# A change to a kernel

A Trainium2 kernel in Tile for eight cores. Each change is traced through the code before it is run; then its result is given, and at the end why.

## The inputs

From the reference program:

~~~python
kernel_name = 'mk_vit_tower_d1_tok_img768_r4_b78b77'
~~~

The reference program's inputs, by name, type and shape, before any split over the cores:

~~~text
x: bfloat16 [64, 12, 224, 224]
L0_tok_channel_weights: bfloat16 [12, 192]
L0_attn_Wqkv_w: bfloat16 [192, 576]
L0_attn_Wqkv_b: bfloat16 [576]
L0_attn_sel_w: bfloat16 [192, 2]
L0_attn_sel_b: bfloat16 [2]
L0_attn_out_w: bfloat16 [192, 192]
L0_attn_out_b: bfloat16 [192]
L0_attn_temperature: bfloat16 [1]
L0_ffn_in_weight: bfloat16 [768, 192]
L0_ffn_in_bias: bfloat16 [768]
L0_ffn_out_weight: bfloat16 [768, 192]
~~~

## The kernel

This version passes the check below. Parts that the changes do not touch are left out, as marked.

~~~python
import ml_dtypes
import numpy as np
import concourse.bass as bass
from concourse import mybir
from concourse.replica_groups import get_cc_xor_peer_info
BF = mybir.dt.bfloat16
F32 = mybir.dt.float32
U32 = mybir.dt.uint32
AF = mybir.ActivationFunctionType
OP = mybir.AluOpType
AX = mybir.AxisListType
PSUM = bass.MemoryType.PSUM
GROUPS = (2, 4, 2)
NB = 8
E = 192
HID = 768
NT = 196
NH = 12
TOP = 14
EPS = 1e-5
UNITS = [(g, m, min(2, n - m)) for g, n in enumerate(GROUPS) for m in range(0, n, 2)]
NEG = -3.0e38
def input_shard_spec():
    return {"x": (("core_a", "core_b", "hbm"), None, None, None)}
class Consts:
    def __init__(self, np_dtype, rows):
        self.parts, self.at, self.width, self.np_dtype, self.rows = [], {}, 0, np_dtype, rows
    def add(self, name, a):
        a = np.asarray(a, np.float32)
        full = np.zeros((self.rows, a.shape[1]), np.float32)
        full[: a.shape[0]] = a
        self.at[name] = (self.width, a.shape)
        self.parts.append(full)
        self.width += a.shape[1]
    def load(self, nc, pool, dt, name, eng):
        arr = np.concatenate(self.parts, 1).astype(self.np_dtype)
        dram = nc.inline_tensor(arr)
        self.tile = pool.tile([self.rows, self.width], dt, name=name)
        eng.dma_start(out=self.tile[:], in_=dram[:, :])
    def __getitem__(self, name):
        o, (p, w) = self.at[name]
        return self.tile[:p, o:o + w]
def make_consts():
# ... lines 44 to 56 left out
    cb.add("iota", 1 + np.tile(np.concatenate([np.arange(0, 196, 2), np.arange(1, 196, 2)])[None], (128, 1)))
# ... lines 58 to 70 left out
    for c in range(12):
        p1[c, 45 + c] = p1[c, 57 + c] = 1
        p2[c, c] = 1
    cs.add("place1", p1)
    cs.add("place2", p2)
    e = np.zeros((1, 128))
    e[0, 82] = 1
    cs.add("e82", e)
    e = np.zeros((1, 128))
    e[0, 12] = 1
    cs.add("e12", e)
    cs.add("ones", np.ones((8, 128)))
    cf = Consts(np.float32, 98)
    cf.add("identf", np.eye(98))
    cf.add("tok", 1 + 2 * np.arange(98)[:, None] + np.arange(2)[None, :])
    cf.add("bmask", np.eye(8))
    return cb, cs, cf
BIAS = 0.006
WARM = 4.5
PATIENCE = 0.5
GAP = 0.3
SEEN = 3400
STAGE = dict(pool=0, expand=20, features=20, masks=40, softmax=40, selected=45, dense=50, output=70)
def P(stage, g):
    return STAGE[stage] + 10 * g
class Stream:
    def __init__(self, gen, prio, t):
        self.gen, self.prio, self.ready = gen, prio, t
        self.want = next(gen)
class Interleave:
    LAT = 0.25
    def __init__(self, pools):
        self.engine, self.events, self.streams, self.table = {}, {}, [], None
        self.free = {k: [(0.0, i) for i in range(n)] for k, n in pools.items()}
        self.released, self.signalled, self.now = [], [], 0.0
        self.streamed, self.filler, self.picked = [], None, None
    def spawn(self, gen, prio):
        self.streams.append(Stream(gen, prio, self.now))
    def release(self, pool, idx):
        self.released.append((pool, idx))
    def signal(self, ev):
        self.signalled.append(ev)
    def start(self, s):
        eng, dur, o = s.want
        t = s.ready
        for ev in o.get("need", ()):
            if ev not in self.events:
                return None
            t = max(t, self.events[ev])
        t = max(t, o.get("at", 0.0))
        if "acq" in o:
            if not self.free[o["acq"]]:
                return None
            t = max(t, min(self.free[o["acq"]])[0])
        if isinstance(dur, dict):
            s.eng = min(dur, key=lambda e: max(t, self.engine.get(e, 0.0)) + dur[e])
            s.dur = dur[s.eng]
        else:
            s.eng, s.dur = eng, dur
        if s.eng:
            t = max(t, self.engine.get(s.eng, 0.0))
        tab = o.get("tab")
        s.early = 0.0
        if tab and tab != self.table:
# ... lines 135 to 154 left out
    def run(self):
        while self.streams:
            best = None
            for s in self.streams:
# ... lines 159 to 162 left out
                if best is None or key < best[1]:
                    best = (t, key, s)
            assert best, [(s.gen.__name__, s.want) for s in self.streams]
            t, _, s = best
            eng, dur, o = s.eng, s.dur, s.want[2]
            self.picked = eng
            if eng == "PE":
                t = self.keep_warm(t)
                self.streamed.append((t, getattr(dur, "cols", 0)))
            send = None
            if "acq" in o:
                slot = min(self.free[o["acq"]])
                self.free[o["acq"]].remove(slot)
                send = slot[1]
            if o.get("tab"):
                self.table = o["tab"]
            end = t + dur
            if eng:
                self.engine[eng] = end
            s.ready = self.now = end + (self.LAT if eng else 0.0)
            try:
                s.want = s.gen.send(send)
                if s.want[2].get("chain"):
                    s.ready = end
            except StopIteration:
                self.streams.remove(s)
            for pool, idx in self.released:
                self.free[pool].append((end + self.LAT, idx))
            for ev in self.signalled:
                self.events[ev] = end + self.LAT
            self.released, self.signalled = [], []
class Pass(float):
    cols = 0
def pe(n, cols, rows=128):
    t = Pass(n * max(0.0265, cols / 1950.0 + 0.0025))
    t.cols = n * cols * rows / 128.0
    return t
def dve(cols, n=1):
    return n * (0.07 + cols / 960.0)
def act(cols, n=1):
    return n * (0.055 + cols / 1200.0)
def pool_(cols, n=1):
    return n * (0.12 + cols / 600.0)
def kernel(tc, ins, outs):
# ... lines 207 to 211 left out
    V, A, G, T = nc.vector, nc.scalar, nc.gpsimd, nc.tensor
    pid = nc.sync.partition_id()
    cb, cs, cf = make_consts()
    NG = len(GROUPS)
    bases = [sum(GROUPS[:i]) for i in range(NG)]
    XB = 4
    with tc.sbuf_pool(name="x", bufs=1) as xp, tc.sbuf_pool(name="w", bufs=1) as wp, \
            tc.tile_pool(name="ps", bufs=1, space=PSUM) as pp:
        def bank(i, shape, dt=F32):
            return pp.tile(shape, dt, name=f"b{i}")
        spare = wp.tile([128, 640], BF, name="spare")
# ... lines 223 to 225 left out
        def load_x(m):
            xt.append(xp.tile([112, 12, 448], BF, name=f"x{m % XB}"))
            nc.sync.dma_start(out=xt[m][:], in_=xv[:, m * 12:(m + 1) * 12, :])
        load_x(0)
        cw = wp.tile([12, E], BF, name="cw")
# ... lines 231 to 234 left out
        selw = wp.tile([96, 2, 2], BF, name="selw")
        G.dma_start(out=selw[:], in_=selw_d.rearrange("(a p) t -> p a t", p=96))
        sc_b = wp.tile([128, 3], BF, name="sc_b")
        G.dma_start(out=sc_b[:, 0:2], in_=selb_d.rearrange("(o t) -> o t", o=1).broadcast_to([128, 2]))
        G.dma_start(out=sc_b[:, 2:3], in_=temp_d.rearrange("(o t) -> o t", o=1).broadcast_to([128, 1]))
        wqkv = wp.tile([96, 2, 608], BF, name="wqkv")
        G.memset(wqkv[:, :, 576:608], 0.0)
        w1 = wp.tile([128, 6, E], BF, name="w1")
        w2 = wp.tile([128, 6, E], BF, name="w2")
        wo = wp.tile([96, 2, E], BF, name="wo")
# ... lines 245 to 248 left out
        b1 = wp.tile([128, 6], BF, name="b1")
        G.dma_start(out=b1[:], in_=b1_d.rearrange("(p a) -> p a", p=128))
        bqkv = wp.tile([96, 6], BF, name="bqkv")
        G.dma_start(out=bqkv[:], in_=bqkv_d.rearrange("(a p) -> p a", p=96))
        bo = wp.tile([1, E], BF, name="bo")
        G.dma_start(out=bo[:], in_=bo_d.rearrange("(o t) -> o t", o=1))
        for m in range(1, XB):
            load_x(m)
        gds, T2s, exs = [], [], []
        for i in range(4):
            t = wp.tile([128, 6, 2, 226], BF, name=f"gd_{i}")
            G.memset(t[:, :, :, 196:226], 0.0)
            gds.append(t)
        for i in range(3):
            t = wp.tile([84, 424], BF, name=f"ex_{i}")
            G.memset(t[:, 392:424], 0.0)
            exs.append(t)
        h1s, Es, TTs, TCs, bds, CTs, lnTs, iws, STs, Us = [], [], [], [], [], [], [], [], [], {}
        for i in range(2):
            t = wp.tile([128, 2, 4, 128], BF, name=f"h1_{i}")
            G.memset(t[:, :, :, 84:128], 0.0)
            h1s.append(t)
        mhalf = wp.tile([128, 8], F32, name="mhalf")
        G.memset(mhalf[:], -0.5)
        for i, n in enumerate(GROUPS):
            t = wp.tile([84, n * 392 + 64], BF, name=f"E_{i}")
            G.memset(t[:, n * 392:], 0.0)
            Es.append(t)
            t = wp.tile([128, n, 226], BF, name=f"T2_{i}")
            G.memset(t[:, :, 196:226], 0.0)
            T2s.append(t)
            t = wp.tile([98, n, 2, 128], BF, name=f"TT_{i}")
            G.memset(t[:, :, :, 24:32], 0.0)
            G.memset(t[:, :, :, 83:128], 0.0)
            G.memset(t[:, :, :, 24:25], 1.0)
            G.memset(t[:, :, :, 44:45], 1.0)
            G.memset(t[:, :, :, 81:82], 1.0)
            TTs.append(t)
            t = wp.tile([98, n, 2, 4, 32], BF, name=f"TC_{i}")
            V.memset(t[:, :, :, :, 12:32], 0.0)
            V.memset(t[:, :, :, :, 12:13], 1.0)
            TCs.append(t)
            t = wp.tile([128, 3, n, TOP], BF, name=f"CT_{i}")
            V.memset(t[:], 0.0)
            CTs.append(t)
            t = wp.tile([97, 2, n * TOP], BF, name=f"lnT_{i}")
            V.memset(t[96:97, :, :], 1.0)
            lnTs.append(t)
            bds.append(wp.tile([n, n, TOP], BF, name=f"bd_{i}"))
            t = wp.tile([n * TOP, n, 226], BF, name=f"ST_{i}")
            G.memset(t[:, :, 196:226], 0.0)
            STs.append(t)
            t = wp.tile([n, 128], BF, name=f"iw_{i}")
            V.memset(t[:], -1.0)
            iws.append(t)
            for m0 in range(0, n, 2):
                nn = min(2, n - m0)
                t = wp.tile([128, nn * 168 + 44], BF, name=f"U_{i}_{m0}")
                V.memset(t[:], 0.0)
                V.tensor_scalar(out=t[96:128, 0:nn * 168].rearrange("p (m h j) -> p m h j", m=nn, h=12), in0=cb["ident"][96:128, 96:96 + TOP].unsqueeze(1).unsqueeze(1).to_broadcast([32, nn, 12, TOP]),
                                scalar1=-100.0, scalar2=None, op0=OP.mult)
                Us[i, m0] = t
        rv = wp.tile([98, 8, NB, 2 * E], BF, name="rv")
        og = rv[:, 0].rearrange("p m (k e) -> p m k e", k=2)
        ov = out.rearrange("(r b) (p k) e -> p r b (k e)", r=8, k=2)
        il = Interleave({"b": 8, "h1": 2, "gd": 4, "ex": 3})
        def filler(i, n):
            t = bank(i, [128, 512])
            for _ in range(n):
                T.matmul(out=t[:, 0:256], lhsT=spare[:, 0:128], rhs=spare[:, 128:384], start=True, stop=True)
        il.filler = filler
        def either(a, v):
            return {"Act": act(a), "DVE": dve(v)}
        def evac(out, in_, scale=None):
            if il.picked == "Act":
                if scale is None:
                    A.copy(out=out, in_=in_)
                else:
                    A.activation(out=out, in_=in_, func=AF.Copy, scale=scale)
            elif scale is None:
                V.tensor_copy(out=out, in_=in_)
            else:
                V.tensor_scalar(out=out, in0=in_, scalar1=scale, scalar2=None, op0=OP.mult)
        W = {}
        def channel_weights():
            cwm = wp.tile([12, 2], F32, name="cwm")
# ... lines 335 to 337 left out
            cwcf = wp.tile([12, E], F32, name="cwcf")
            V.tensor_scalar(out=cwcf[:], in0=cw[:], scalar1=cwm[:, 1:2], scalar2=None, op0=OP.subtract)
            cwc = wp.tile([12, E], BF, name="cwc")
# ... lines 341 to 346 left out
            cTf = wp.tile([96, 2, 12], F32, name="cTf")
            V.tensor_copy(out=cTf[:], in_=pt[:])
            cT = wp.tile([96, 2, 2, 12], BF, name="cT")
            V.tensor_copy(out=cT[:, :, 0, :], in_=cTf[:])
            V.tensor_tensor(out=cT[:, :, 1, :], in0=cTf[:], in1=cT[:, :, 0, :], op=OP.subtract)
            dsel = wp.tile([96, 2], F32, name="dsel")
            V.tensor_tensor(out=dsel[:], in0=selw[:, :, 1], in1=selw[:, :, 0], op=OP.subtract)
            il.release("b", i)
            W.update(cwc=cwc, cT=cT)
            il.signal("cT")
            i = yield "PE", 0.4, dict(acq="b")
            pq = bank(i, [12, 16])
            for a in range(2):
                T.matmul(out=pq[:, 0:12], lhsT=cTf[:, a, :], rhs=cTf[:, a, :], start=a == 0, stop=a == 1)
            for a in range(2):
                T.matmul(out=pq[:, 12:13], lhsT=cTf[:, a, :], rhs=dsel[:, a:a + 1], start=a == 0, stop=a == 1)
            yield "DVE", 0.8, {}
            mq = wp.tile([12, 13], F32, name="mq")
            V.tensor_scalar(out=mq[:, 0:12], in0=pq[:, 0:12], scalar1=1.0 / E, scalar2=None, op0=OP.mult)
            V.tensor_copy(out=mq[:, 12:13], in_=pq[:, 12:13])
            w3s = wp.tile([12, 50], BF, name="w3s")
            V.memset(w3s[:, 25:37], 0.0)
            V.tensor_copy(out=w3s[:, 0:12], in_=cb["ident"][0:12, 0:12])
            V.tensor_copy(out=w3s[:, 12:25], in_=mq[:])
            V.tensor_tensor(out=w3s[:, 37:50], in0=mq[:], in1=w3s[:, 12:25], op=OP.subtract)
            il.release("b", i)
            i = yield "PE", 0.1, dict(acq="b")
            p3 = bank(i, [84, 50])
            T.matmul(out=p3[:], lhsT=cs["rep"], rhs=w3s[:], start=True, stop=True)
            yield "DVE", 0.6, {}
            w3 = wp.tile([84, 50], BF, name="w3")
            V.tensor_copy(out=w3[:], in_=p3[:])
            sc = wp.tile([128, 3], F32, name="sc")
            V.tensor_copy(out=sc[:, 2:3], in_=sc_b[:, 2:3])
            V.reciprocal(out=sc[:, 0:1], in_=sc[:, 2:3])
            V.tensor_tensor(out=sc[:, 2:3], in0=sc_b[:, 1:2], in1=sc_b[:, 0:1], op=OP.subtract)
            V.tensor_tensor(out=sc[:, 1:2], in0=sc[:, 2:3], in1=sc[:, 0:1], op=OP.mult)
            il.release("b", i)
            W.update(w3=w3, sc=sc)
            il.signal("w3")
        def ffn_weights():
            cTp = wp.tile([97, 2, 128], BF, name="cTp")
            w1b = wp.tile([128, 6, 97], BF, name="w1b")
            w1t = wp.tile([97, 2, HID], BF, name="w1t")
            wf1 = wp.tile([128, HID], BF, name="wf1")
            wres = wp.tile([128, 193], BF, name="wres")
            w2n = wp.tile([128, 6, E], BF, name="w2n")
            wresn = wp.tile([83, E], BF, name="wresn")
            W.update(w1t=w1t, wf1=wf1, wres=wres, w2n=w2n, wresn=wresn)
            yield "DVE", 0.7, dict(need=["cT"], at=9.0)
            V.memset(cTp[:], 0.0)
            V.memset(cTp[96:97, 1, 81:82], 1.0)
# ... lines 399 to 401 left out
            for a in range(2):
                i = yield "PE", 0.6, dict(acq="b")
                pw = bank(i, [96 + a, HID], BF)
                for c in range(6):
                    T.transpose(out=pw[:, c * 128:(c + 1) * 128], in_=w1b[:, c, :] if a else w1[:, c, 0:96], identity=cb["ident"])
                if a:
                    yield "DVE", 0.5, {}
                    V.tensor_copy(out=w1t[0:97, 1, :], in_=pw[:])
                else:
                    yield "Act", 0.7, {}
                    A.copy(out=w1t[0:96, 0, :], in_=pw[:])
# ... lines 413 to 434 left out
        def attention_weights():
            aq = wp.tile([96, 2, 13], F32, name="aq")
            ak = wp.tile([96, 2, 12], F32, name="ak")
            av = wp.tile([96, 2, 32], BF, name="av")
            akm = wp.tile([96, 2, 6, 12], F32, name="akm")
            avm = wp.tile([96, 2, 12, 32], BF, name="avm")
            gh = wp.tile([13, 2, 144], BF, name="gh")
            gflat = wp.tile([45, 12 * 45 + 83], BF, name="gbig")
            gbig = gflat[:, 0:540].rearrange("p (h c) -> p h c", h=12)
            fh = wp.tile([128, 3, E], BF, name="fh")
# ... lines 445 to 501 left out
        def pool_image(g, m, s):
# ... lines 503 to 506 left out
            for c in range(12):
                if c and c % 3 == 0:
                    yield "PE", pe(12, 28, 112), dict(chain=True)
                for jh in range(2):
                    for r in range(2):
# ... lines 512 to 518 left out
            A.copy(out=hh[:, 0, :, 0:84], in_=p1v)
            yield "DVE", dve(336), {}
            V.tensor_tensor(out=hh[:, 1, :, 0:84], in0=p1v, in1=hh[:, 0, :, 0:84], op=OP.subtract)
            il.release("b", i)
            if m == 0:
                s["p2i"] = yield "PE", pe(8, 7), dict(acq="b")
                s["p2"] = bank(s["p2i"], [128, s["n"], 2, 14])
                il.signal(("p2", g))
            else:
                yield "PE", pe(8, 7), dict(need=[("p2", g)])
            for ih in range(2):
                for jh in range(2):
                    for l in range(2):
                        T.matmul(out=s["p2"][:, m, ih, jh * 7:(jh + 1) * 7], lhsT=hh[:, l, jh * 2 + ih, :],
                                 rhs=cb["ind"][:, jh * 7:(jh + 1) * 7], start=l == 0, stop=l == 1)
            il.release("h1", h)
            il.signal(("pooled", g, m))
        def expand(g, s):
            n, Et = s["n"], Es[g]
            yield "DVE", dve(28 * n, 2), dict(need=[("pooled", g, m) for m in range(n)])
            hi2 = wp.tile([84, n, 2, 14], BF, name=f"hi2_{g}")
            lo2 = wp.tile([84, n, 2, 14], BF, name=f"lo2_{g}")
            p2 = s["p2"]
            V.tensor_copy(out=hi2[:], in_=p2[:84])
            V.tensor_tensor(out=lo2[:], in0=p2[:84], in1=hi2[:], op=OP.subtract)
            il.release("b", s["p2i"])
            Ev = Et[:, :n * 392].rearrange("p (m l i a j) -> p m l i a j", m=n, l=2, i=2, a=7)
            mk = cb["mask7"].unsqueeze(1).unsqueeze(3).to_broadcast([84, n, 7, 14])
            def half(eng, l, src, ih):
                eng.tensor_tensor(out=Ev[:, :, l, ih], in0=src[:, :, ih, :].unsqueeze(2).to_broadcast([84, n, 7, 14]), in1=mk, op=OP.mult)
            def low():
                yield "Pool", pool_(98 * n), {}
                half(G, 1, lo2, 0)
                yield "Pool", pool_(98 * n), {}
                half(G, 1, lo2, 1)
                il.signal(("Elo", g))
            il.spawn(low(), P("expand", g))
            yield "DVE", dve(49 * n, 2), {}
            half(V, 0, hi2, 0)
            half(V, 0, hi2, 1)
            i = yield "PE", pe(6 * n, 25, 84), dict(acq="b", need=[("Elo", g), "w3"])
            p3 = bank(i, [128, n, 2, 25])
            w3 = W["w3"]
            for m in range(n):
                for k in range(2):
                    hi = Et[:, bass.ds(m * 392 + k, 128, step=2)]
                    lo = Et[:, bass.ds(m * 392 + 196 + k, 128, step=2)]
                    T.matmul(out=p3[:, m, k, :], lhsT=hi, rhs=w3[:, 0:25], start=True, stop=False)
                    T.matmul(out=p3[:, m, k, :], lhsT=hi, rhs=w3[:, 25:50], start=False, stop=False)
                    T.matmul(out=p3[:, m, k, :], lhsT=lo, rhs=w3[:, 0:25], start=False, stop=True)
            yield "DVE", dve(24 * n, 3) + 0.4, {}
            pk = wp.tile([98, n, 2, 25], F32, name=f"pk_{g}")
            V.tensor_copy(out=pk[:], in_=p3[:98])
            il.release("b", i)
            pr = wp.tile([98, n, 2, 12], F32, name=f"pr_{g}")
            V.tensor_tensor(out=pr[:], in0=pk[:, :, :, 0:12], in1=pk[:, :, :, 12:24], op=OP.mult)
            stt = wp.tile([98, 9, n, 2], F32, name=f"st_{g}")
            var, ve, rstd, s1, t1, t2, rr, r2, dd = [stt[:, i] for i in range(9)]
            V.tensor_reduce(out=var, in_=pr[:], axis=AX.X, op=OP.add)
            V.tensor_scalar(out=ve, in0=var, scalar1=EPS, scalar2=None, op0=OP.add)
            yield "Pool", 0.1 + 0.41 * n, {}
            mh = mhalf[:98, :2 * n].rearrange("p (a b) -> p a b", b=2)
            G.tensor_tensor(out=rstd, in0=ve, in1=mh, op=OP.pow)
            ddT = wp.tile([98, 2, n], F32, name=f"ddT_{g}")
            s.update(pk=pk, var=var, rstd=rstd, s1=s1, t2=t2, rr=rr, r2=r2, dd=dd, mh=mh, ddT=ddT)
            il.spawn(features(g, s), P("features", g))
            yield "DVE", 0.3, {}
            sc = W["sc"]
            V.tensor_tensor(out=t1, in0=pk[:, :, :, 24], in1=rstd, op=OP.mult)
            V.tensor_scalar(out=ddT.rearrange("p k n -> p n k"), in0=t1, scalar1=sc[:98, 0:1], scalar2=sc[:98, 1:2], op0=OP.mult, op1=OP.add)
            il.signal(("dd", g))
            i = yield "PE", 0.35, dict(acq="b")
            pd = bank(i, [n, 98, 2])
            for k in range(2):
                T.transpose(out=pd[:, :, k], in_=ddT[:, k, :], identity=cf["identf"])
            yield "DVE", 1.9, {}
            pdf = pd.rearrange("m p k -> m (p k)")
            v16 = wp.tile([n, 16], F32, name=f"v16_{g}")
            i16 = wp.tile([n, 16], U32, name=f"i16_{g}")
            dw_ = wp.tile([n, 196], F32, name=f"dw_{g}")
            V.max(out=v16[:, 0:8], in_=pdf)
            V.match_replace(out=dw_[:], in_to_replace=v16[:, 0:8], in_values=pdf, imm_value=NEG)
            V.max_index(out=i16[:, 0:8], in_max=v16[:, 0:8], in_values=pdf)
            V.max(out=v16[:, 8:16], in_=dw_[:])
            V.max_index(out=i16[:, 8:16], in_max=v16[:, 8:16], in_values=dw_[:])
            bd = bds[g]
            iw = iws[g]
            V.tensor_scalar(out=iw[:, 96:96 + TOP], in0=i16[:, 0:TOP], scalar1=1.0, scalar2=None, op0=OP.add)
            V.tensor_tensor(out=bd[:], in0=iw[:, 96:96 + TOP].unsqueeze(1).to_broadcast([n, n, TOP]),
                            in1=cf["bmask"][:n, :n].unsqueeze(2).to_broadcast([n, n, TOP]), op=OP.mult)
            il.release("b", i)
            R = s["R"]
            i = yield "PE", 0.2, dict(acq="b")
            pi = bank(i, [128, R + 2 * n])
            T.matmul(out=pi[:, R + n:R + 2 * n], lhsT=iw[:], rhs=cb["ident"][:n, :n], start=True, stop=True)
            T.matmul(out=pi[:, 0:R], lhsT=cs["ones"][:n, :], rhs=bd[:], start=True, stop=True)
            T.matmul(out=pi[:R, R:R + n], lhsT=bd[:], rhs=cb["ident"][:n, :n], start=True, stop=True)
            yield "DVE", dve(TOP * n, 2) + 0.16, {}
            S = wp.tile([98, 2, n, TOP], BF, name=f"S_{g}")
            for k in range(2):
                V.tensor_scalar(out=S[:, k], in0=pi[:98, 0:R].rearrange("p (m s) -> p m s", m=n), scalar1=cf["tok"][:, k:k + 1], scalar2=None, op0=OP.is_equal)
            ic = wp.tile([128, 2 * n], F32, name=f"ic_{g}")
            V.tensor_copy(out=ic[96:128, n:2 * n], in_=pi[96:128, R + n:R + 2 * n])
            V.tensor_copy(out=ic[:R, 0:n], in_=pi[:R, R:R + n])
            il.release("b", i)
            s.update(S=S, ic=ic)
            il.signal(("S", g))
            il.spawn(masks(g, s), P("masks", g))
            TT = TTs[g]
            i = yield "PE", pe(2 * n, TOP, 98), dict(acq="b", need=[("TT", g)])
            pt = bank(i, [128, n, TOP])
            for m in range(n):
                for k in range(2):
                    T.matmul(out=pt[:, m, :], lhsT=TT[:, m, k, :], rhs=S[:, k, m, :], start=k == 0, stop=k == 1)
            il.signal(("gathered", g))
            yield "DVE", dve(TOP * n), {}
            Ts = wp.tile([83, n, TOP], BF, name=f"Ts_{g}")
            V.tensor_copy(out=Ts[:], in_=pt[:83])
            il.release("b", i)
            s["Ts"] = Ts
            il.signal(("Ts", g))
            for m0 in range(0, n, 2):
                il.spawn(attend(g, m0, min(2, n - m0), s), P("softmax", g))
            il.spawn(selected(g, s), P("selected", g))
            il.spawn(unselected(g, s), P("dense", g))
            i = yield "PE", 0.2, dict(acq="b", need=["wf1"])
            phs = bank(i, [R, 193])
            T.matmul(out=phs[:], lhsT=Ts[:], rhs=W["wres"][0:83], start=True, stop=True)
            yield None, either(193, 193), {}
            hs = wp.tile([R, 193], F32, name=f"hs_{g}")
            evac(out=hs[:], in_=phs[:])
            il.release("b", i)
            s["hs"] = hs
            il.signal(("hs", g))
        def features(g, s):
            n, TT, TC = s["n"], TTs[g], TCs[g]
            pk, rstd, s1, t2, var, rr, r2, dd, mh = [s[k] for k in ("pk", "rstd", "s1", "t2", "var", "rr", "r2", "dd", "mh")]
            P_ = pk[:, :, :, 0:12]
            pn = wp.tile([98, n, 2, 12], F32, name=f"pn_{g}")
            f = lambda a, b: TT[:, :, :, a:b]
            yield "DVE", dve(24 * n) + 0.5, {}
            V.tensor_tensor(out=pn[:], in0=P_, in1=rstd.unsqueeze(3).to_broadcast([98, n, 2, 12]), op=OP.mult)
            V.tensor_scalar(out=s1, in0=rstd, scalar1=1.0, scalar2=None, op0=OP.add)
            V.tensor_tensor(out=t2, in0=s1, in1=var, op=OP.mult)
            V.tensor_tensor(out=t2, in0=t2, in1=s1, op=OP.mult)
            V.tensor_scalar(out=t2, in0=t2, scalar1=EPS, scalar2=None, op0=OP.add)
            def tanh():
                yield "Act", 0.1, dict(need=[("dd", g)])
                A.activation(out=dd, in_=s["ddT"].rearrange("p k n -> p n k"), func=AF.Tanh, scale=0.5)
                il.signal(("tanh", g))
            il.spawn(tanh(), P("features", g))
            yield "Pool", 0.1 + 0.41 * n + 0.4 + pool_(24 * n, 2), {}
            G.tensor_tensor(out=rr, in0=t2, in1=mh, op=OP.pow)
            G.tensor_tensor(out=r2, in0=rr, in1=s1, op=OP.mult)
            G.tensor_copy(out=f(45, 57), in_=P_)
            G.tensor_tensor(out=f(57, 69), in0=P_, in1=f(45, 57), op=OP.subtract)
            yield "Pool", pool_(24 * n, 4), {}
            G.tensor_copy(out=f(0, 12), in_=pn[:])
            G.tensor_copy(out=f(32, 44), in_=pn[:])
            G.tensor_tensor(out=f(12, 24), in0=pn[:], in1=f(0, 12), op=OP.subtract)
            G.tensor_tensor(out=f(69, 81), in0=P_, in1=r2.unsqueeze(3).to_broadcast([98, n, 2, 12]), op=OP.mult)
            yield "Pool", 0.15 + pool_(96 * n), dict(need=[("tanh", g)])
            G.tensor_scalar(out=f(82, 83), in0=dd.unsqueeze(3), scalar1=0.5, scalar2=0.5, op0=OP.mult, op1=OP.add)
            il.signal(("TT", g))
            il.spawn(keys(g, s), P("features", g))
            G.tensor_copy(out=TC.rearrange("p n k b c -> p (n k) b c")[:, :, :, 0:12],
                          in_=pn.rearrange("p n k c -> p (n k) c").unsqueeze(2).to_broadcast([98, 2 * n, 4, 12]))
        def keys(g, s):
            n, TT = s["n"], TTs[g]
            i = yield "PE", pe(2 * n, 98, 98), dict(acq="b", need=[("TT", g)])
            pT = bank(i, [128, n, 2, 98], BF)
            for m in range(n):
                for k in range(2):
                    T.transpose(out=pT[:, m, k, :], in_=TT[:, m, k, :], identity=cb["ident"][:98, :98])
            yield None, either(196 * n, 196 * n), {}
            T2 = T2s[g]
            evac(out=T2[:, :, 0:196], in_=pT.rearrange("p n k t -> p n (k t)"))
            il.release("b", i)
            s["T2"] = T2
            il.signal(("T2", g))
            for m0 in range(0, n, 2):
                il.spawn(dense(g, m0, min(2, n - m0), s), P("dense", g))
        def masks(g, s):
            n, R, ic = s["n"], s["R"], s["ic"]
            ST = STs[g]
            yield "DVE", 0.18 * n, dict(need=[("T2", g)])
            for m in range(n):
                V.tensor_scalar(out=s["T2"][96:128, m, 0:196], in0=cb["iota"][96:128], scalar1=ic[96:128, n + m:n + m + 1], scalar2=100.0, op0=OP.is_gt, op1=OP.mult)
            il.signal(("mb", g))
            yield "DVE", 0.18 * n, {}
            for m in range(n):
                V.tensor_scalar(out=ST[:, m, 0:196], in0=cb["iota"][:R], scalar1=ic[:R, m:m + 1], scalar2=None, op0=OP.is_equal)
            il.signal(("ST", g))
        def attend(g, m0, nn, s):
# ... lines 713 to 717 left out
            U = Us[g, m0]
# ... lines 719 to 724 left out
            for a in range(nn):
                il.spawn(softmax(g, m0 + a, a, U, s), P("softmax", g))
            i = None
            for a in range(nn):
                if a == 0:
                    i = yield "PE", pe(2, 168, 98), dict(need=[("at", g, m0 + a)], acq="b")
                    pc = bank(i, [128, nn, 168])
                else:
                    yield "PE", pe(2, 168, 98), dict(need=[("at", g, m0 + a)])
                for k in range(2):
                    T.matmul(out=pc[:, a, :], lhsT=TC[:, m0 + a, k].rearrange("p b c -> p (b c)"), rhs=s["at", m0 + a][:, k, :], start=k == 0, stop=k == 1)
            pcv = pc.rearrange("p m (t b j) -> p b m t j", t=3, b=4)
            yield None, {"Act": act(42 * nn, 4), "DVE": dve(42 * nn, 4)}, {}
            for b in range(4):
                evac(out=CT[32 * b:32 * b + 13, :, m0:m0 + nn, :].rearrange("p t m j -> p m t j"), in_=pcv[32 * b:32 * b + 13, b])
            il.release("b", i)
            il.signal(("CT", g, m0))
        def softmax(g, m, a, U, s):
            R = s["R"]
            i = yield "PE", pe(2, 196), dict(acq="b", need=[("mb", g), ("T2", g)])
            ps = bank(i, [128, 2, 196])
            for q in range(2):
                T.matmul(out=ps[:, q, :], lhsT=U[:, a * 168 + q * 84:a * 168 + q * 84 + 128], rhs=s["T2"][:, m, 0:196], start=True, stop=True)
            yield "DVE", dve(392), {}
            nm = wp.tile([84, 2], F32, name=f"nm_{g}_{m}")
            V.tensor_reduce(out=nm[:], in_=ps[:84], axis=AX.X, op=OP.max, negate=True)
            e = yield "Act", act(196, 2) + 0.3, dict(tab="X", acq="ex")
            ex = exs[e]
            sm = wp.tile([84, 2], F32, name=f"sm_{g}_{m}")
            for q in range(2):
                A.activation(out=ex[:, q * 196:(q + 1) * 196], in_=ps[:84, q, :], func=AF.Exp, bias=nm[:, q:q + 1], accum_out=sm[:, q:q + 1])
            il.release("b", i)
            yield "DVE", 0.45, {}
            V.reciprocal(out=sm[:], in_=sm[:])
            dg = wp.tile([84, 2, 84], BF, name=f"dg_{g}_{m}")
            V.tensor_tensor(out=dg[:], in0=cb["ident"][:84, :84].unsqueeze(1).to_broadcast([84, 2, 84]),
                            in1=sm.unsqueeze(2).to_broadcast([84, 2, 84]), op=OP.mult)
            i = yield "PE", pe(4, 84, 84), dict(acq="b")
            pe_ = bank(i, [128, 2, 168])
            for q in range(2):
                for k in range(2):
                    T.matmul(out=pe_[:, k, q * 84:(q + 1) * 84], lhsT=ex[:, q * 196 + k * 98:q * 196 + k * 98 + 128], rhs=dg[:, q, :], start=True, stop=True)
            at = wp.tile([98, 2, 168], BF, name=f"at_{g}_{m}")
            yield None, either(336, 336), {}
# ... lines 769 to 771 left out
            s["at", m] = at
            il.signal(("at", g, m))
        def selected(g, s):
            n, R = s["n"], s["R"]
            CT, lnT = CTs[g], lnTs[g]
            i = yield "PE", pe(3, 192), dict(acq="b", need=[("CT", g, m0) for m0 in range(0, n, 2)] + [("hs", g), "fh"])
            pz = bank(i, [R, E])
            for t in range(3):
                T.matmul(out=pz[:], lhsT=CT[:, t], rhs=W["fh"][:, t, :], start=t == 0, stop=t == 2)
            yield "DVE", 1.0, {}
            hs = s["hs"]
            h2 = wp.tile([R, E], F32, name=f"h2_{g}")
            V.scalar_tensor_tensor(out=h2[:], in0=pz[:], scalar=hs[:, 192:193], in1=hs[:, 0:E], op0=OP.mult, op1=OP.add)
            il.release("b", i)
            bs = wp.tile([R, 10], F32, name=f"bs_{g}")
            V.bn_stats(out=bs[:, 0:6], in_=h2[:])
            V.bn_aggr(out=bs[:, 6:8], in_=bs[:, 0:6])
            V.tensor_scalar(out=bs[:, 8:9], in0=bs[:, 7:8], scalar1=EPS, scalar2=None, op0=OP.add)
            yield "Pool", 0.5, {}
            G.tensor_tensor(out=bs[:, 9:10], in0=bs[:, 8:9], in1=mhalf[:R, 0:1], op=OP.pow)
            yield "DVE", dve(192), {}
            ln = wp.tile([R, E], BF, name=f"ln_{g}")
            V.tensor_scalar(out=ln[:], in0=h2[:], scalar1=bs[:, 6:7], scalar2=bs[:, 9:10], op0=OP.subtract, op1=OP.mult)
            i = yield "PE", pe(2, R), dict(acq="b")
            pl = bank(i, [96, 2, R], BF)
            for a in range(2):
                T.transpose(out=pl[:, a, :], in_=ln[:, a * 96:(a + 1) * 96], identity=cb["ident"][:R, :R])
            yield "DVE", dve(2 * R), {}
            V.tensor_copy(out=lnT[0:96], in_=pl[:])
            il.release("b", i)
            gs = wp.tile([128, 6, R], BF, name=f"gs_{g}")
            step = 6
            w1t = W["w1t"]
            for c0 in range(0, 6, step):
                i = yield "PE", pe(2 * step, R, 97), dict(acq="b", need=["wf1"])
                ph = bank(i, [128, step, R])
                for c in range(step):
                    d = c0 + c
                    T.matmul(out=ph[:, c, :], lhsT=w1t[0:96, 0, d * 128:(d + 1) * 128], rhs=lnT[0:96, 0, :], start=True, stop=False)
                    T.matmul(out=ph[:, c, :], lhsT=w1t[:, 1, d * 128:(d + 1) * 128], rhs=lnT[:, 1, :], start=False, stop=True)
                yield "Act", act(step * R), dict(tab="G")
                A.activation(out=gs[:, c0:c0 + step], in_=ph[:], func=AF.Gelu)
                il.release("b", i)
            i = yield "PE", pe(6, 192), dict(acq="b", need=[("gu", g), "w2n"])
            py = bank(i, [R, E])
            T.matmul(out=py[:], lhsT=s["Ts"][:], rhs=W["wresn"][:], start=True, stop=False)
            for c in range(6):
                T.matmul(out=py[:], lhsT=s["gu"][:, c, :], rhs=W["w2n"][:, c, :], start=False, stop=False)
            yield "PE", pe(6, 192), dict(chain=True)
            for c in range(6):
                T.matmul(out=py[:], lhsT=gs[:, c, :], rhs=w2[:, c, :], start=False, stop=c == 5)
            yield "DVE", dve(192), {}
            os_ = wp.tile([R, E], BF, name=f"os_{g}")
# ... lines 825 to 828 left out
        def unselected(g, s):
            R = s["R"]
            i = yield "PE", pe(6, R), dict(acq="b", need=["wf1"])
            ph = bank(i, [128, 6, R])
            for c in range(6):
                T.matmul(out=ph[:, c, :], lhsT=W["wf1"][0:83, c * 128:(c + 1) * 128], rhs=s["Ts"][:], start=True, stop=True)
            yield "Act", act(6 * R), dict(tab="G")
            gu = wp.tile([128, 6, R], BF, name=f"gu_{g}")
            A.activation(out=gu[:], in_=ph[:], func=AF.Gelu)
            il.release("b", i)
            s["gu"] = gu
            il.signal(("gu", g))
# ... lines 841 to 844 left out
            def hidden(c):
                i = yield "PE", pe(1, 196 * nn), dict(acq="b", need=["wf1"])
                ph1 = bank(i, [128, nn, 196])
                T.matmul(out=ph1[:], lhsT=W["wf1"][:, c * 128:(c + 1) * 128], rhs=T2[:, m0:m0 + nn, 0:196], start=True, stop=True)
                yield "Act", act(196 * nn), dict(tab="G")
                A.activation(out=gd[:, c, 0:nn, 0:196], in_=ph1[:], func=AF.Gelu)
                il.release("b", i)
                il.signal(("gd", g, m0, c))
                if c + 2 < 6:
                    il.spawn(hidden(c + 2), P("dense", g))
# ... lines 855 to 881 left out
        def sender(cc, u, g, m0, n):
            yield "Pool", 1.0, dict(need=[("og", g, m0 + m) for m in range(n)])
            send(nc, tc, cc, u, bases[g] + m0, n, rv, ov, pid)
# ... lines 885 to 896 left out
ENGINES = {mybir.EngineType.PE, mybir.EngineType.Activation, mybir.EngineType.DVE, mybir.EngineType.Pool, mybir.EngineType.SP}
def send(nc, tc, cc, i, base, n, rv, ov, pid):
    for arm in tc.SwitchCoreId([mybir.EngineType.Pool], n=256):
        rank = arm.logical % 8
        if rank == 0:
            if not base:
                cc.wait_entry_barrier(synchronizes=[rv[:, r] for r in range(1, 8)])
            total = 0
            for r in range(1, 8):
                info = get_cc_xor_peer_info(arm.logical + r, xor_bit=r, node_id_4=arm.node_id_4)
                total += bin(info.peer_dma_mask).count("1")
            cc.wait_inc(cc.sems[i], total, acquire=[rv[:, r, base:base + n, :] for r in range(1, 8)])
        else:
            info = get_cc_xor_peer_info(arm.logical, xor_bit=rank, node_id_4=arm.node_id_4)
            cc.remote_dma(rv[:, rank, base:base + n, :], rv[:, 0, base:base + n, :], remote_sem=cc.sems[i],
                          pid=info.peer_pid, routing_id=info.peer_routing_id, dma_engine_mask=info.peer_dma_mask)
    for m in range(base, base + n):
        nc.sync.dma_start(out=ov[:, :, m, :], in_=rv[:, :, m, :], cond=pid == 0, cond_hint=False)
~~~

## The check

Each version is built for the chip and then run in the instruction-level simulator with its race detector on. The run must end, and the outputs must be finite and agree with the reference within bounds. A version can fail by a data race, a semaphore race, a deadlock, NaN or inf, wrong values, a read of memory that it has not written, or a refusal by the build. The simulator fills memory that was never written with NaN and refuses most reads of bytes that still belong to an earlier tile. Tile gives a tile its slot at its first write; tiles of one tag take their slots in the order in which the code first writes them, while other ready work may be reordered; a deadlock over slots is found when the kernel is built.

## Change 1, to the kernel above

~~~diff
--- before.py
+++ after.py
@@ -99,6 +99,7 @@
         self.want = next(gen)
 class Interleave:
     LAT = 0.25
+    SAME = 0.13
     def __init__(self, pools):
         self.engine, self.events, self.streams, self.table = {}, {}, [], None
         self.free = {k: [(0.0, i) for i in range(n)] for k, n in pools.items()}
@@ -179,11 +180,10 @@
             end = t + dur
             if eng:
                 self.engine[eng] = end
-            s.ready = self.now = end + (self.LAT if eng else 0.0)
+            self.now = end + (self.LAT if eng else 0.0)
             try:
                 s.want = s.gen.send(send)
-                if s.want[2].get("chain"):
-                    s.ready = end
+                s.ready = end if s.want[2].get("chain") or not eng else end + (self.SAME if s.want[0] == eng else self.LAT)
             except StopIteration:
                 self.streams.remove(s)
             for pool, idx in self.released:
@@ -268,8 +268,6 @@
             t = wp.tile([128, 2, 4, 128], BF, name=f"h1_{i}")
             G.memset(t[:, :, :, 84:128], 0.0)
             h1s.append(t)
-        mhalf = wp.tile([128, 8], F32, name="mhalf")
-        G.memset(mhalf[:], -0.5)
         for i, n in enumerate(GROUPS):
             t = wp.tile([84, n * 392 + 64], BF, name=f"E_{i}")
             G.memset(t[:, n * 392:], 0.0)
@@ -380,7 +378,7 @@
             V.tensor_copy(out=sc[:, 2:3], in_=sc_b[:, 2:3])
             V.reciprocal(out=sc[:, 0:1], in_=sc[:, 2:3])
             V.tensor_tensor(out=sc[:, 2:3], in0=sc_b[:, 1:2], in1=sc_b[:, 0:1], op=OP.subtract)
-            V.tensor_tensor(out=sc[:, 1:2], in0=sc[:, 2:3], in1=sc[:, 0:1], op=OP.mult)
+            V.tensor_scalar(out=sc[:, 1:2], in0=sc[:, 2:3], scalar1=sc[:, 0:1], scalar2=0.5, op0=OP.mult, op1=OP.mult)
             il.release("b", i)
             W.update(w3=w3, sc=sc)
             il.signal("w3")
@@ -535,11 +533,12 @@
             il.signal(("pooled", g, m))
         def expand(g, s):
             n, Et = s["n"], Es[g]
-            yield "DVE", dve(28 * n, 2), dict(need=[("pooled", g, m) for m in range(n)])
+            yield "DVE", dve(28 * n), dict(need=[("pooled", g, m) for m in range(n)])
             hi2 = wp.tile([84, n, 2, 14], BF, name=f"hi2_{g}")
             lo2 = wp.tile([84, n, 2, 14], BF, name=f"lo2_{g}")
             p2 = s["p2"]
             V.tensor_copy(out=hi2[:], in_=p2[:84])
+            yield "DVE", dve(28 * n), {}
             V.tensor_tensor(out=lo2[:], in0=p2[:84], in1=hi2[:], op=OP.subtract)
             il.release("b", s["p2i"])
             Ev = Et[:, :n * 392].rearrange("p (m l i a j) -> p m l i a j", m=n, l=2, i=2, a=7)
@@ -566,44 +565,49 @@
                     T.matmul(out=p3[:, m, k, :], lhsT=hi, rhs=w3[:, 0:25], start=True, stop=False)
                     T.matmul(out=p3[:, m, k, :], lhsT=hi, rhs=w3[:, 25:50], start=False, stop=False)
                     T.matmul(out=p3[:, m, k, :], lhsT=lo, rhs=w3[:, 0:25], start=False, stop=True)
-            yield "DVE", dve(24 * n, 3) + 0.4, {}
+            yield "DVE", dve(50 * n), {}
             pk = wp.tile([98, n, 2, 25], F32, name=f"pk_{g}")
             V.tensor_copy(out=pk[:], in_=p3[:98])
             il.release("b", i)
+            yield "DVE", dve(24 * n), {}
             pr = wp.tile([98, n, 2, 12], F32, name=f"pr_{g}")
             V.tensor_tensor(out=pr[:], in0=pk[:, :, :, 0:12], in1=pk[:, :, :, 12:24], op=OP.mult)
+            yield "DVE", dve(24 * n) + 0.03, {}
+            sc = W["sc"]
             stt = wp.tile([98, 9, n, 2], F32, name=f"st_{g}")
             var, ve, rstd, s1, t1, t2, rr, r2, dd = [stt[:, i] for i in range(9)]
             V.tensor_reduce(out=var, in_=pr[:], axis=AX.X, op=OP.add)
-            V.tensor_scalar(out=ve, in0=var, scalar1=EPS, scalar2=None, op0=OP.add)
+            V.tensor_scalar(out=t1, in0=pk[:, :, :, 24], scalar1=sc[:98, 0:1], scalar2=None, op0=OP.mult)
             yield "Pool", 0.1 + 0.41 * n, {}
-            mh = mhalf[:98, :2 * n].rearrange("p (a b) -> p a b", b=2)
-            G.tensor_tensor(out=rstd, in0=ve, in1=mh, op=OP.pow)
+            G.tensor_scalar(out=rstd, in0=var, scalar1=EPS, scalar2=-0.5, op0=OP.add, op1=OP.pow)
             ddT = wp.tile([98, 2, n], F32, name=f"ddT_{g}")
-            s.update(pk=pk, var=var, rstd=rstd, s1=s1, t2=t2, rr=rr, r2=r2, dd=dd, mh=mh, ddT=ddT)
+            s.update(pk=pk, var=var, rstd=rstd, s1=s1, t2=t2, rr=rr, r2=r2, dd=dd, ddT=ddT)
             il.spawn(features(g, s), P("features", g))
-            yield "DVE", 0.3, {}
-            sc = W["sc"]
-            V.tensor_tensor(out=t1, in0=pk[:, :, :, 24], in1=rstd, op=OP.mult)
-            V.tensor_scalar(out=ddT.rearrange("p k n -> p n k"), in0=t1, scalar1=sc[:98, 0:1], scalar2=sc[:98, 1:2], op0=OP.mult, op1=OP.add)
+            yield "DVE", 0.08, {}
+            V.tensor_tensor(out=ddT.rearrange("p k n -> p n k"), in0=t1, in1=rstd, op=OP.mult)
             il.signal(("dd", g))
             i = yield "PE", 0.35, dict(acq="b")
             pd = bank(i, [n, 98, 2])
             for k in range(2):
                 T.transpose(out=pd[:, :, k], in_=ddT[:, k, :], identity=cf["identf"])
-            yield "DVE", 1.9, {}
+            yield "DVE", 0.27, {}
             pdf = pd.rearrange("m p k -> m (p k)")
             v16 = wp.tile([n, 16], F32, name=f"v16_{g}")
             i16 = wp.tile([n, 16], U32, name=f"i16_{g}")
             dw_ = wp.tile([n, 196], F32, name=f"dw_{g}")
             V.max(out=v16[:, 0:8], in_=pdf)
+            yield "DVE", 0.54, {}
             V.match_replace(out=dw_[:], in_to_replace=v16[:, 0:8], in_values=pdf, imm_value=NEG)
             V.max_index(out=i16[:, 0:8], in_max=v16[:, 0:8], in_values=pdf)
+            yield "DVE", 0.27, dict(chain=True)
             V.max(out=v16[:, 8:16], in_=dw_[:])
+            yield "DVE", 0.27, {}
             V.max_index(out=i16[:, 8:16], in_max=v16[:, 8:16], in_values=dw_[:])
             bd = bds[g]
             iw = iws[g]
+            yield "DVE", 0.08, {}
             V.tensor_scalar(out=iw[:, 96:96 + TOP], in0=i16[:, 0:TOP], scalar1=1.0, scalar2=None, op0=OP.add)
+            yield "DVE", 0.13, {}
             V.tensor_tensor(out=bd[:], in0=iw[:, 96:96 + TOP].unsqueeze(1).to_broadcast([n, n, TOP]),
                             in1=cf["bmask"][:n, :n].unsqueeze(2).to_broadcast([n, n, TOP]), op=OP.mult)
             il.release("b", i)
@@ -652,27 +656,31 @@
             il.signal(("hs", g))
         def features(g, s):
             n, TT, TC = s["n"], TTs[g], TCs[g]
-            pk, rstd, s1, t2, var, rr, r2, dd, mh = [s[k] for k in ("pk", "rstd", "s1", "t2", "var", "rr", "r2", "dd", "mh")]
+            pk, rstd, s1, t2, var, rr, r2, dd = [s[k] for k in ("pk", "rstd", "s1", "t2", "var", "rr", "r2", "dd")]
             P_ = pk[:, :, :, 0:12]
             pn = wp.tile([98, n, 2, 12], F32, name=f"pn_{g}")
             f = lambda a, b: TT[:, :, :, a:b]
-            yield "DVE", dve(24 * n) + 0.5, {}
-            V.tensor_tensor(out=pn[:], in0=P_, in1=rstd.unsqueeze(3).to_broadcast([98, n, 2, 12]), op=OP.mult)
+            yield "DVE", 0.16, {}
+            V.scalar_tensor_tensor(out=t2, in0=rstd, scalar=1.0, in1=var, op0=OP.add, op1=OP.mult)
             V.tensor_scalar(out=s1, in0=rstd, scalar1=1.0, scalar2=None, op0=OP.add)
-            V.tensor_tensor(out=t2, in0=s1, in1=var, op=OP.mult)
+            yield "DVE", 0.08, {}
             V.tensor_tensor(out=t2, in0=t2, in1=s1, op=OP.mult)
-            V.tensor_scalar(out=t2, in0=t2, scalar1=EPS, scalar2=None, op0=OP.add)
+            def norm():
+                yield "DVE", dve(24 * n), {}
+                V.tensor_tensor(out=pn[:], in0=P_, in1=rstd.unsqueeze(3).to_broadcast([98, n, 2, 12]), op=OP.mult)
+                il.signal(("pn", g))
+            il.spawn(norm(), P("features", g))
             def tanh():
                 yield "Act", 0.1, dict(need=[("dd", g)])
-                A.activation(out=dd, in_=s["ddT"].rearrange("p k n -> p n k"), func=AF.Tanh, scale=0.5)
+                A.activation(out=dd, in_=s["ddT"].rearrange("p k n -> p n k"), func=AF.Tanh, scale=0.5, bias=W["sc"][:98, 1:2])
                 il.signal(("tanh", g))
             il.spawn(tanh(), P("features", g))
             yield "Pool", 0.1 + 0.41 * n + 0.4 + pool_(24 * n, 2), {}
-            G.tensor_tensor(out=rr, in0=t2, in1=mh, op=OP.pow)
+            G.tensor_scalar(out=rr, in0=t2, scalar1=EPS, scalar2=-0.5, op0=OP.add, op1=OP.pow)
             G.tensor_tensor(out=r2, in0=rr, in1=s1, op=OP.mult)
             G.tensor_copy(out=f(45, 57), in_=P_)
             G.tensor_tensor(out=f(57, 69), in0=P_, in1=f(45, 57), op=OP.subtract)
-            yield "Pool", pool_(24 * n, 4), {}
+            yield "Pool", pool_(24 * n, 4), dict(need=[("pn", g)])
             G.tensor_copy(out=f(0, 12), in_=pn[:])
             G.tensor_copy(out=f(32, 44), in_=pn[:])
             G.tensor_tensor(out=f(12, 24), in0=pn[:], in1=f(0, 12), op=OP.subtract)
@@ -754,8 +762,9 @@
             for q in range(2):
                 A.activation(out=ex[:, q * 196:(q + 1) * 196], in_=ps[:84, q, :], func=AF.Exp, bias=nm[:, q:q + 1], accum_out=sm[:, q:q + 1])
             il.release("b", i)
-            yield "DVE", 0.45, {}
+            yield "DVE", 0.08, {}
             V.reciprocal(out=sm[:], in_=sm[:])
+            yield "DVE", 0.25, {}
             dg = wp.tile([84, 2, 84], BF, name=f"dg_{g}_{m}")
             V.tensor_tensor(out=dg[:], in0=cb["ident"][:84, :84].unsqueeze(1).to_broadcast([84, 2, 84]),
                             in1=sm.unsqueeze(2).to_broadcast([84, 2, 84]), op=OP.mult)
@@ -778,17 +787,18 @@
             pz = bank(i, [R, E])
             for t in range(3):
                 T.matmul(out=pz[:], lhsT=CT[:, t], rhs=W["fh"][:, t, :], start=t == 0, stop=t == 2)
-            yield "DVE", 1.0, {}
+            yield "DVE", 0.27, {}
             hs = s["hs"]
             h2 = wp.tile([R, E], F32, name=f"h2_{g}")
             V.scalar_tensor_tensor(out=h2[:], in0=pz[:], scalar=hs[:, 192:193], in1=hs[:, 0:E], op0=OP.mult, op1=OP.add)
             il.release("b", i)
             bs = wp.tile([R, 10], F32, name=f"bs_{g}")
+            yield "DVE", 0.27, {}
             V.bn_stats(out=bs[:, 0:6], in_=h2[:])
+            yield "DVE", 0.08, {}
             V.bn_aggr(out=bs[:, 6:8], in_=bs[:, 0:6])
-            V.tensor_scalar(out=bs[:, 8:9], in0=bs[:, 7:8], scalar1=EPS, scalar2=None, op0=OP.add)
             yield "Pool", 0.5, {}
-            G.tensor_tensor(out=bs[:, 9:10], in0=bs[:, 8:9], in1=mhalf[:R, 0:1], op=OP.pow)
+            G.tensor_scalar(out=bs[:, 9:10], in0=bs[:, 7:8], scalar1=EPS, scalar2=-0.5, op0=OP.add, op1=OP.pow)
             yield "DVE", dve(192), {}
             ln = wp.tile([R, E], BF, name=f"ln_{g}")
             V.tensor_scalar(out=ln[:], in0=h2[:], scalar1=bs[:, 6:7], scalar2=bs[:, 9:10], op0=OP.subtract, op1=OP.mult)
~~~

### Trace

1. The hunks, in order.
   - `Interleave` gets `SAME = 0.13`.
   - `run` sets `s.ready` after the `send`, with `SAME`, `LAT` or no delay.
   - The `mhalf` tile and its memset go.
   - `sc[:, 1:2]` becomes a `tensor_scalar` with an extra factor 0.5.
   - `expand`: the hi2/lo2 step is split. The p3 evacuation is split. `ve` is no longer written. `t1` is computed from `sc[:98, 0:1]`, and `rstd` comes from a Pool add-then-pow. `ddT` loses its bias, and the top-14 chain is cut into smaller steps.
   - `features`: `t2` is fused, `pn` moves into a new stream `norm` with event `("pn", g)`, tanh gets a bias, and `rr` is an add-then-pow.
   - `softmax`: the reciprocal is split from `dg`.
   - `selected`: the steps are split, `bs[:, 8:9]` goes, and the pow reads `bs[:, 7:8]`.

2. `run`. Could a stream be left with a stale `ready`? After a successful `send`, one assignment sets it: `end` for a chain or a step without an engine, otherwise `end + 0.13` or `end + 0.25`. On `StopIteration` the stream is removed, so nothing reads it. `spawn` reads `self.now`, which is still set before the `send`. A next want of `None` (the `either` steps) differs from the engine name and takes `LAT`. These times choose the emission order, the engine of an `either` step and the slot that an `acq` takes; the waits between conflicting accesses come from the dependencies tracked between tile accesses. `start`, part of `run` and `keep_warm` are partly left out, but the printed assignment closes this.

3. Slots of the generator. Could the new order strand streams on the 8 "b" slots, tripping `assert best`? The new steps carry no `acq`, so the number held per stream is unchanged. The long holders on the printed lines are `p2` (one per group, at most 3) and `pc` in `attend`, which first waits for `("at", g, m0)` and then may hold its bank while the second `at` is pending. With groups (2, 4, 2) there are 1 + 2 + 1 = 4 attend streams. That is at most 7 such holds, leaving one bank for the others. Their shorter holds proceed to an evacuation with no event wait, or with waits on work already under way, except that `ps` in `softmax` is also held while the stream waits for an `ex` slot, whose holder needs another bank for `pe_`. The new event wait, `("pn", g)`, holds no bank. On the printed lines no cycle was found, though this count does not exclude one through `ex`; the left-out parts of `attend` and `dense` cannot be checked.

4. `mhalf`. Its printed readers were `mh` in `expand`, the `rr` line in `features` and the pow in `selected`. All three are rewritten, and `mh` leaves both `s.update` and the unpacking list. The new names list `pk, rstd, s1, t2, var, rr, r2, dd`, and each is in `s.update`. Left-out lines cannot be searched for it.

5. Legality of the Pool operations. `G.tensor_scalar(out=rstd, in0=var, scalar1=EPS, scalar2=-0.5, op0=OP.add, op1=OP.pow)` has only SBUF operands, in fp32, with immediate scalars. The kernel already runs a two-op `G.tensor_scalar` (the 82:83 column) and a Pool pow on two tensors. The Trainium skill names PSUM as the memory forbidden to GpSimd; `stt` and `bs` are SBUF. The Trainium skill does not say whether pow is allowed in this particular form, so a small risk stays. The value is (var + EPS)^-0.5, the same as before.

6. The score. Before: dd = pk24·rstd·sc0 + sc1, with sc1 = (b1 − b0)/temp. Now ddT = pk24·sc0·rstd, lower by a constant. Does top-14 still pick the same tokens? A constant added to all 196 entries of a row changes no order, and `v16` is used only for finding indices, apart from roundings near a tie. The printed readers of `ddT` are the transposes and tanh. Tanh was tanh(0.5·dd); it is now tanh(0.5·ddT + bias) with bias = `sc[:98, 1:2]` = (b1 − b0)·(1/temp)·0.5. The Trainium skill's ScalarE page gives func(scale·in + bias), with bias applied after scale, so the halved bias is exactly what is needed. The sc hunk and the tanh hunk agree.

7. Who writes `sc` before the new read? `expand` fetches `W["sc"]` after the p3 step, whose `need` includes `"w3"`; that event is signalled after `W.update(w3=w3, sc=sc)`. The `t1` line has a [98, 1] fp32 scalar and a [98, n, 2] stream. Tanh runs after `("dd", g)`, which is later still.

8. `t2`. Before: s1·var·s1 + EPS with s1 = rstd + 1. Now `scalar_tensor_tensor` gives (rstd + 1)·var, the next step multiplies by s1, and `rr` adds EPS before the pow. It is the same quantity. Both inputs start at partition 0, so no quadrant mismatch arises. `ve` and `bs[:, 8:9]` are never written now; are they read? No printed line reads either: `ve` only stays in the unpacking, and the pow in `selected` takes `bs[:, 7:8]`, written by `bn_aggr` into 6:8. No NaN reaches an operand there.

9. `pn`. The risk is that Pool code reads it before `norm` has emitted the write, since tracking follows emission order. The first Pool step reads only `t2`, `s1` and `P_`, so it may precede `norm`. The second, with the three `pn` reads, has `need=[("pn", g)]`, and the TC copy comes later in the same generator. The signal is the last statement of `norm`; `run` processes `self.signalled` after the `StopIteration` handler, so it is not lost. `norm` itself needs nothing pending: `rstd` was emitted before `features` was spawned.

10. The top-14 split, for n = 4. `V.max` writes v16[:, 0:8]; `match_replace` writes `dw_`; `max_index` writes i16[:, 0:8]; the second max reads `dw_`; then come i16[:, 8:16], `iw`, `bd`. Could another stream's DVE work in between break the pairing of value load and search? Each call names its values in `in_to_replace` or `in_max`, both in SBUF, and a yield falls only between calls. `pd` is released after `bd`, past its last read.

11. Other splits. `lo2` reads `p2` before `il.release("b", s["p2i"])`, which moved with it. `pk` is copied before p3's release. In `softmax` the release of `ps` precedes the split, and `i` is reassigned only at the next PE yield. In `selected`, `pz` is released after h2. Space shrinks by 32 bytes per partition with `mhalf`.

12. Weighing. No fault was found. The riskiest new access is the Pool read of `pn` from another stream, closed by `need=[("pn", g)]`; the bias change is closed by the extra 0.5. What remains is the Pool pow form and a rounding-sensitive selection. The forecast is a pass.

Verdict before the run: it passes the check (chance of passing: 88 in 100).

### Result

The version was refused by the build.

~~~text
AssertionError: tensor_scalar on nc.gpsimd: op0=add and op1=pow must each be one of bypass, add, subtract, mult, max, min, is_equal, is_gt, is_ge, is_le, is_lt, the Pool engine's TENSOR_SCALAR op set (neuron-cc: NCC_IXCG966 "Instruction engine check failed (Pool)"; a bit-vector op pair is a Vector-engine-only form there, NCC_IBIR766). not_equal and the bit-vector ops run on nc.vector.tensor_scalar; divide, pow, mod and abs_max on neither engine's tensor_scalar
~~~

## Trying a fix

The build refuses `tensor_scalar` on `nc.gpsimd` with op0=add and op1=pow, because `pow` is outside the Pool op set that it lists. Change 1 brings in this form in three places: `rstd` in `expand`, `rr` in `features` and `bs[:, 9:10]` in `selected`. The pair add, pow is the same in all three, so the message does not single one out. Step 5 weighed this form as a small risk and let it pass. The message adds that `pow` is on neither engine's `tensor_scalar`, so moving the lines to `nc.vector` would not help. The repair needs the exponent as a tensor again, through the Pool `tensor_tensor` pow that the passing kernel ran, and EPS added beforehand. `mhalf` returns, and the three adds run on VectorE as before; every other part of the change stays.

~~~diff
--- before.py
+++ after.py
@@ -269,4 +269,6 @@
             G.memset(t[:, :, :, 84:128], 0.0)
             h1s.append(t)
+        mhalf = wp.tile([128, 8], F32, name="mhalf")
+        G.memset(mhalf[:], -0.5)
         for i, n in enumerate(GROUPS):
             t = wp.tile([84, n * 392 + 64], BF, name=f"E_{i}")
@@ -578,7 +580,9 @@
             var, ve, rstd, s1, t1, t2, rr, r2, dd = [stt[:, i] for i in range(9)]
             V.tensor_reduce(out=var, in_=pr[:], axis=AX.X, op=OP.add)
+            V.tensor_scalar(out=ve, in0=var, scalar1=EPS, scalar2=None, op0=OP.add)
             V.tensor_scalar(out=t1, in0=pk[:, :, :, 24], scalar1=sc[:98, 0:1], scalar2=None, op0=OP.mult)
             yield "Pool", 0.1 + 0.41 * n, {}
-            G.tensor_scalar(out=rstd, in0=var, scalar1=EPS, scalar2=-0.5, op0=OP.add, op1=OP.pow)
+            mh = mhalf[:98, :2 * n].rearrange("p (a b) -> p a b", b=2)
+            G.tensor_tensor(out=rstd, in0=ve, in1=mh, op=OP.pow)
             ddT = wp.tile([98, 2, n], F32, name=f"ddT_{g}")
             s.update(pk=pk, var=var, rstd=rstd, s1=s1, t2=t2, rr=rr, r2=r2, dd=dd, ddT=ddT)
@@ -666,4 +670,5 @@
             yield "DVE", 0.08, {}
             V.tensor_tensor(out=t2, in0=t2, in1=s1, op=OP.mult)
+            V.tensor_scalar(out=t2, in0=t2, scalar1=EPS, scalar2=None, op0=OP.add)
             def norm():
                 yield "DVE", dve(24 * n), {}
@@ -677,5 +682,6 @@
             il.spawn(tanh(), P("features", g))
             yield "Pool", 0.1 + 0.41 * n + 0.4 + pool_(24 * n, 2), {}
-            G.tensor_scalar(out=rr, in0=t2, scalar1=EPS, scalar2=-0.5, op0=OP.add, op1=OP.pow)
+            mh = mhalf[:98, :2 * n].rearrange("p (a b) -> p a b", b=2)
+            G.tensor_tensor(out=rr, in0=t2, in1=mh, op=OP.pow)
             G.tensor_tensor(out=r2, in0=rr, in1=s1, op=OP.mult)
             G.tensor_copy(out=f(45, 57), in_=P_)
@@ -798,6 +804,7 @@
             yield "DVE", 0.08, {}
             V.bn_aggr(out=bs[:, 6:8], in_=bs[:, 0:6])
+            V.tensor_scalar(out=bs[:, 8:9], in0=bs[:, 7:8], scalar1=EPS, scalar2=None, op0=OP.add)
             yield "Pool", 0.5, {}
-            G.tensor_scalar(out=bs[:, 9:10], in0=bs[:, 7:8], scalar1=EPS, scalar2=-0.5, op0=OP.add, op1=OP.pow)
+            G.tensor_tensor(out=bs[:, 9:10], in0=bs[:, 8:9], in1=mhalf[:R, 0:1], op=OP.pow)
             yield "DVE", dve(192), {}
             ln = wp.tile([R, E], BF, name=f"ln_{g}")
~~~

All three refused calls become the add and the Pool `tensor_tensor` pow that already passed. `mhalf` brings back only the 32 bytes per partition that the passing kernel had, and each add is emitted before its pow. The refusal came at build, so a fault behind it may still show: the new emission order, the moved bias of tanh, or a token selection changed by rounding near a tie. These look unlikely, and a pass is expected. Chance of passing: 88 in 100.

The patched version passed the check.

The run confirms that the build takes the patched version and that it passes the check; it was not run on a chip. The patch cures the fault: the refused form is gone from all three places. It gives up the removal of `mhalf` and the fused additions of EPS, so three VectorE instructions return. The step costs in those yields still omit them. No run tested one of the three places alone.

## Why change 1 failed

The builder tests both ops of a `tensor_scalar` on `nc.gpsimd` against that instruction's own list, and the power op is not in it. The rule comes from the message. Before the change these lines were protected by their form: EPS was added on VectorE, and Pool raised one tensor to another in `tensor_tensor`.

On a chip. The build refuses this version, so no program exists and nothing reaches a chip.

The trace in hindsight. Step 5 went wrong. It quoted the very `rstd` line and asked whether it was legal, but tested only memory, dtype and immediates. It leaned on two precedents that do not combine: the two-op `G.tensor_scalar` on the 82:83 column uses `OP.mult` and `OP.add`, and the existing pow is `G.tensor_tensor`, another instruction. It then left the form open as "a small risk", and step 12 forecast a pass over it.

The printed code gave a hint. The removed lines kept a whole `mhalf` tile of -0.5 and, in `expand`, `features` and `selected`, separate `V.tensor_scalar` additions of EPS to feed a Pool `tensor_tensor` pow. A constant tile where an immediate would do suggests that the immediate form is not available. It is a hint and no proof.

Step 4 checked that no printed reader of `mhalf` was orphaned, but not why the tile existed. Steps 6 and 9, on the halved bias and on `("pn", g)`, hold; the patched version keeps both and passes.

To carry over. When a change fuses an op on the Pool engine into `tensor_scalar`, check each of op0 and op1 against that instruction's own op set: a `pow` that is legal in `tensor_tensor` there is refused in `tensor_scalar`.
